# A change to a kernel

A Trainium2 kernel in Tile for eight cores. Each change is traced through the code before it is run; then its result is given, and at the end why.

## The inputs

From the reference program:

~~~python
kernel_name = 'mk_macaron_d1_jaxref_r8_2dfe1f'
_drawn_inputs = setup_float32
def setup_float32(seed: int=0):
    np.random.seed(seed)
    _w = jnp.asarray
    def _L0_attn_setup():
        import jax, jax.numpy as jnp
        import numpy as np
        HEADS = 16
        DIM_HEAD = 64
        SEG = 64
        THETA = 10000.0
        NEG_INF = -1e+30
        def _rotate_half(t):
            t2 = t.reshape(*t.shape[:-1], t.shape[-1] // 2, 2)
            return jnp.stack((-t2[..., 1], t2[..., 0]), axis=-1).reshape(t.shape)
        key = jax.random.key(0)
        ks = jax.random.split(key, 4)
        b, n, d = (2, 512, 128)
        dim_inner = HEADS * DIM_HEAD
        seq = jax.random.normal(ks[0], (b, n, d), dtype=jnp.float32)
        g_norm = jnp.ones((d,), dtype=jnp.float32)
        W_qkv = jax.random.normal(ks[1], (d, 3 * dim_inner), dtype=jnp.float32) * d ** (-0.5)
        W_out = jax.random.normal(ks[2], (dim_inner, d), dtype=jnp.float32) * dim_inner ** (-0.5)
        pm = jax.random.normal(ks[3], (2, HEADS, 16, DIM_HEAD), dtype=jnp.float32) * 0.02
        return {'seq': seq, 'g_norm': g_norm, 'W_qkv': W_qkv, 'W_out': W_out, 'pm': pm}
    _L0_attn_in = _L0_attn_setup()
    def _L0_ffn_setup():
        import jax, jax.numpy as jnp
        import numpy as np
        D_MODEL = 128
        N_EXPERTS = 8
        TOP_K = 2
        HIDDEN = 4 * D_MODEL
        key = jax.random.key(0)
        ks = jax.random.split(key, 6)
        B, S = (2, 256)
        x = jax.random.normal(ks[0], (B, S, D_MODEL), dtype=jnp.float32)
        shared_w1 = jax.random.normal(ks[1], (HIDDEN, D_MODEL), dtype=jnp.float32) * 0.02
        shared_w2 = jax.random.normal(ks[2], (D_MODEL, HIDDEN), dtype=jnp.float32) * 0.02
        experts_w1 = jax.random.normal(ks[3], (N_EXPERTS, HIDDEN, D_MODEL), dtype=jnp.float32) * 0.02
        experts_w2 = jax.random.normal(ks[4], (N_EXPERTS, D_MODEL, HIDDEN), dtype=jnp.float32) * 0.02
        gate_w = jax.random.normal(ks[5], (N_EXPERTS, D_MODEL), dtype=jnp.float32) * 0.02
        return {'x': x, 'shared_w1': shared_w1, 'shared_w2': shared_w2, 'experts_w1': experts_w1, 'experts_w2': experts_w2, 'gate_w': gate_w}
    _L0_ffn_in = _L0_ffn_setup()
    _d = {'L0_attn_seq': _L0_attn_in['seq'], 'L0_attn_g_norm': _L0_attn_in['g_norm'], 'L0_attn_W_qkv': _L0_attn_in['W_qkv'], 'L0_attn_W_out': _L0_attn_in['W_out'], 'L0_attn_pm': _L0_attn_in['pm'], 'L0_ffn_shared_w1': _L0_ffn_in['shared_w1'], 'L0_ffn_shared_w2': _L0_ffn_in['shared_w2'], 'L0_ffn_experts_w1': _L0_ffn_in['experts_w1'], 'L0_ffn_experts_w2': _L0_ffn_in['experts_w2'], 'L0_ffn_gate_w': _L0_ffn_in['gate_w']}
    _x0 = _d['L0_attn_seq']
    _d['L0_attn_seq'] = jax.random.normal(jax.random.fold_in(jax.random.key(0), 1), (8, 256, 128), dtype=_x0.dtype)
    del _x0
    return _d
def setup_float32(seed=0):
    import zlib
    import numpy as np
    out = dict(_drawn_inputs(seed))
    spreads = {'L0_attn_g_norm': (1.0, 0.2)}
    factors = {'L0_attn_pm': 31.897}
    for name, (base, spread) in spreads.items():
        noise = np.random.default_rng([zlib.crc32(name.encode()), seed]).standard_normal(out[name].shape)
        drawn = base * np.exp(spread * noise) if base else spread * noise
        out[name] = jnp.asarray(drawn.astype(out[name].dtype))
    for name, factor in factors.items():
        out[name] = (out[name] * factor).astype(out[name].dtype)
    return out
def setup_inputs():
    return {k: jnp.asarray(v).astype(jnp.bfloat16) for k, v in setup_float32(0).items()}
~~~

## The kernel

This version passes the check below.

~~~python
import numpy as np
import ml_dtypes
import concourse.bass as bass
import concourse.tile as tile
from concourse import mybir
BF = mybir.dt.bfloat16
F32 = mybir.dt.float32
AF = mybir.ActivationFunctionType
OP = mybir.AluOpType
AX = mybir.AxisListType
NEG = -1.0e30
BIG = 3.0e38
EPS_LN = 1e-5
EPS_RMS = float(np.finfo(np.float32).eps)
NWARM = 17
EPS_ATT = EPS_RMS * EPS_LN / (1.0 + EPS_RMS)
ALL = [list(range(8))]
def input_shard_spec():
    return {"L0_attn_seq": (("core_a", "core_b", "hbm"), None, None)}
def _consts():
    p = np.arange(128)
    c = p % 32
    t = np.arange(256)
    inv = 1.0 / (np.float32(10000.0) ** (np.arange(0, 64, 2, dtype=np.float32) / np.float32(64)))
    ang = t[None, :].astype(np.float32) * inv[c][:, None]
    cos, sin = np.cos(ang), np.sin(ang)
    i64 = np.arange(64)
    mask = np.where(i64[None, :] <= (p % 64)[:, None], 0.0, NEG)
    maskT = np.zeros((128, 64))
    maskT[64:] = np.where(i64[:, None] <= i64[None, :], 0.0, NEG)
    idd = np.concatenate([np.eye(64)] * 2)
    lsel = np.zeros((128, 4, 2, 64))
    psel = np.zeros((128, 2, 4, 16))
    dlt = np.zeros((128, 4))
    for seg in range(2):
        for h4 in range(4):
            for g in range(4):
                r = 32 * seg + h4 * 4 + g
                lsel[r, h4, seg] = -1.0
                psel[r, seg, h4] = -1.0
                dlt[r, g] = 1.0
    lsel[64:] = np.eye(64)[:, None, None, :]
    rt = np.zeros((128, 4, 64))
    rt[64:] = maskT[64:, None, :]
    hm = np.zeros((128, 8))
    sm = np.zeros((128, 2))
    for r in range(128):
        hm[r, r // 32] = 1.0
        hm[r, 4 + (r // 16) % 4] = 1.0
        sm[r, r // 64] = 1.0
    parts = [("ident", np.eye(128)), ("hm", hm), ("idd", idd), ("dlt", dlt), ("sm", sm), ("mask", mask), ("cos", cos), ("sin", sin),
             ("lsel", lsel.reshape(128, -1)), ("psel", psel.reshape(128, -1)), ("rt", rt.reshape(128, -1)), ("rt1", rt.reshape(128, -1))]
    off, o = {}, 0
    for n, a in parts:
        off[n] = (o, o + a.shape[1])
        o += a.shape[1]
    arr = np.concatenate([a for _, a in parts], axis=1).astype(ml_dtypes.bfloat16)
    return arr, off
def kernel(tc, ins, outs):
    nc = tc.nc
    with tc.tile_pool(name="w", bufs=1) as wp, tc.tile_pool(name="sb", bufs=1) as sb, \
            tc.tile_pool(name="wk", bufs=2) as wk:
        _body(nc, tc, ins, outs, wp, sb, wk)
def _body(nc, tc, ins, outs, wp, sb, wk):
    pp = tc.psum_pool(name="ps", bufs=1)
    ppool = pp.__enter__()
    ps = dict(n=0, h=[], y=[])
    def banks(h=None, y=None, hl="", yl=""):
        ps["h"], ps["y"] = h or ps["h"], y or ps["y"]
        ps["hl"], ps["yl"] = [int(c) for c in hl], [int(c) for c in yl]
    def bank(kind):
        if ps[kind + "l"]:
            return ps[kind + "l"].pop(0)
        ps[kind].append(ps[kind].pop(0))
        return ps[kind][-1]
    banks(hl="020020420420", yl="456" "6745" "67676767453")
    def ptile(shape, dt, b):
        ps["n"] += 1
        return ppool.tile(shape, dt, name=f"ps{ps['n']}", offset=2048 * b)
    def hps():
        return ptile([128, 2, 512], F32, bank("h"))
    def yps(shape=(128, 512), dt=F32):
        return ptile(list(shape), dt, bank("y"))
    arr, off = _consts()
    NA = off["hm"][1]
    cd = nc.inline_tensor(arr, name="kconst")
    xin = ins["L0_attn_seq"][0].rearrange("(c p) d -> p c d", p=128)
    xbf = sb.tile([128, 2, 128], BF, name="xbf")
    nc.sync.dma_start(out=xbf[:], in_=xin)
    warm = wp.tile([128, 256], BF, name="warm")
    nc.vector.memset(warm[:], 0.0)
    tiny = wp.tile([1, 8], F32, name="tiny")
    nc.scalar.activation(tiny[:, 0:1], warm[0:1, 0:1], AF.Silu)
    cst = wp.tile([128, arr.shape[1]], BF, name="cst")
    nc.scalar.dma_start(out=cst[:, 0:NA], in_=cd[:, 0:NA])
    def C(n, rows=slice(0, 128)):
        a, b = off[n]
        return cst[rows, a:b]
    ident = C("ident")
    gw = wp.tile([8, 128], BF, name="gw")
    nc.scalar.dma_start(out=gw[:], in_=ins["L0_ffn_gate_w"][:, :])
    pmk = wp.tile([16, 1024], BF, name="pmk")
    nc.scalar.dma_start(out=pmk[:].rearrange("p (h d) -> p h d", d=64), in_=ins["L0_attn_pm"][0].rearrange("h p d -> p h d"))
    s1n = wp.tile([128, 4, 128], BF, name="s1n")
    nc.scalar.dma_start(out=s1n[:], in_=ins["L0_ffn_shared_w1"].rearrange("(p c) d -> p c d", c=4))
    s2n = wp.tile([128, 512], BF, name="s2n")
    nc.scalar.dma_start(out=s2n[:], in_=ins["L0_ffn_shared_w2"][:, :])
    w1T, w2T = [], []
    w1d = ins["L0_ffn_experts_w1"].rearrange("e h d -> (e h) d")
    w2d = ins["L0_ffn_experts_w2"].rearrange("e d h -> (e d) h")
    gn = wp.tile([128, 1], BF, name="gn")
    pmv = wp.tile([128, 4, 64], BF, name="pmv")
    def pm_loads():
        for s in range(2):
            nc.gpsimd.dma_start(out=pmv[64 * s:64 * s + 64], in_=ins["L0_attn_pm"][1].rearrange("(g h) p d -> (h p) g d", h=4))
        nc.gpsimd.dma_start(out=gn[:], in_=ins["L0_attn_g_norm"].rearrange("(d o) -> d o", o=1))
    w1t, w2t = [], []
    for lo in range(0, 8, 2):
        w1t.append(wp.tile([128, 1, 1024], BF, name=f"w1_{lo}"))
        w2t.append(wp.tile([128, 4, 256], BF, name=f"w2_{lo}"))
        for r in range(2):
            w1T.append(lambda c, a=w1t[-1], r=r: a[:, 0, r * 512 + c * 128: r * 512 + c * 128 + 128])
            w2T.append(lambda c, b=w2t[-1], r=r: b[:, c, r * 128:(r + 1) * 128])
    for w, k in ((1, 0), (2, 0), (1, 1), (2, 1), (1, 2), (1, 3), (2, 2), (2, 3)):
        if w == 1:
            nc.sync.dma_start_transpose(out=w1t[k][:], in_=w1d[k * 1024:k * 1024 + 1024, :])
        else:
            nc.sync.dma_start_transpose(out=w2t[k][:], in_=w2d[k * 256:k * 256 + 256, :])
    sw1 = wp.tile([128, 4, 128], BF, name="sw1")
    sw2 = wp.tile([128, 4, 128], BF, name="sw2")
    w1T.append(lambda c: sw1[:, c, :])
    w2T.append(lambda c: sw2[:, c, :])
    wq = wp.tile([128, 3072], BF, name="wq")
    nc.sync.dma_start(out=wq[:, 0:2048], in_=ins["L0_attn_W_qkv"][:, 0:2048])
    nc.sync.dma_start(out=cst[:, NA:], in_=cd[:, NA:])
    nc.sync.dma_start(out=wq[:, 2048:3072], in_=ins["L0_attn_W_qkv"][:, 2048:3072])
    wo = wp.tile([128, 8, 128], BF, name="wo")
    nc.sync.dma_start(out=wo[:], in_=ins["L0_attn_W_out"].rearrange("(c p) d -> p c d", p=128))
    mhalf = wp.tile([128, 2], F32, name="mhalf")
    nc.gpsimd.memset(mhalf[:], -0.5)
    mv = wp.tile([128, 2, 8], F32, name="mv")
    nc.gpsimd.memset(mv[:], -BIG)
    lx = wp.tile([128, 2, 16], F32, name="lx")
    nc.gpsimd.memset(lx[:], -BIG)
    lsel, psel = C("lsel").rearrange("p (h j) -> p h j", j=128), C("psel")
    RT = [C(n).rearrange("p (g i) -> p g i", i=64) for n in ("rt", "rt1")]
    m2, vaug = [], []
    for T in range(2):
        c = wp.tile([128, 32], BF, name=f"m2_{T}")
        nc.gpsimd.memset(c[:], 0.0)
        m2.append(c)
        c = wp.tile([128, 16, 65], BF, name=f"vaug{T}")
        nc.gpsimd.memset(c[:, :, 64:65], 1.0)
        vaug.append(c)
    gwT = wp.tile([128, 8], BF, name="gwT")
    def ln_stats(xts, eps):
        n = len(xts)
        mvv = wk.tile([128, 2, 2], F32, name="bnag", tag="bnag")
        sts = []
        for xt in xts:
            st = wk.tile([128, 6], F32, name="bnst", tag="bnst")
            nc.vector.bn_stats(st[:], xt)
            sts.append(st)
        for i in range(n):
            nc.vector.bn_aggr(mvv[:, i], sts[i][:])
        rs = wk.tile([128, 2], F32, name="rs", tag="rs")
        nc.vector.tensor_scalar(mvv[:, 0:n, 1], mvv[:, 0:n, 1], scalar1=eps, scalar2=None, op0=OP.add)
        nc.gpsimd.tensor_tensor(rs[:, 0:n], mvv[:, 0:n, 1], mhalf[:, 0:n], OP.pow)
        return [(mvv[:, i], rs[:, i:i + 1]) for i in range(n)]
    def ln_xn(xt, mr):
        xn = wk.tile([128, 128], BF, name="xn", tag="xn")
        nc.vector.tensor_scalar(xn[:], xt, scalar1=mr[0][:, 0:1], scalar2=mr[1], op0=OP.subtract, op1=OP.mult)
        return xn
    def ln_tr(xn, big=False):
        if big:
            tp = hps()[:, 0, 0:64].bitcast(BF)
        else:
            tp = yps((128, 128), BF)[:]
        nc.tensor.transpose(tp, xn[:], ident)
        return tp
    def ln_evac(dst, tp, scale=None):
        if scale is None:
            nc.vector.tensor_copy(dst, tp)
        else:
            nc.vector.tensor_scalar(dst, tp, scalar1=scale, scalar2=None, op0=OP.mult)
    def gate_pe(xnTs):
        lp = yps()
        for i, x in enumerate(xnTs):
            nc.tensor.matmul(lp[:, i * 8:i * 8 + 8], x, gwT[:], start=True, stop=True, skip_group_check=True)
        return lp
    def gating(lp, Ts):
        n, t0 = len(Ts), Ts[0]
        L = lx[:, t0:t0 + n]
        nc.vector.tensor_copy(L[:, :, 0:8], lp[:, 0:8 * n].rearrange("p (n e) -> p n e", e=8))
        yield
        m8 = wk.tile([128, 2, 8], F32, name="m8", tag="m8")
        for i in range(n):
            nc.vector.max(m8[:, i], L[:, i, 0:8])
        d = wk.tile([128, 2], F32, name="gd", tag="gd")
        nc.gpsimd.tensor_tensor(d[:, 0:n], m8[:, 0:n, 0], m8[:, 0:n, 1], OP.subtract)
        w = wk.tile([128, 2, 8], F32, name="gw2", tag="gw2")
        for i in range(n):
            nc.gpsimd.tensor_scalar(w[:, i], L[:, i, 0:8], scalar1=m8[:, i, 0:1], scalar2=2.0, op0=OP.is_ge, op1=OP.mult)
        nc.gpsimd.tensor_scalar(w[:, 0:n], w[:, 0:n], scalar1=-1.0, scalar2=None, op0=OP.add)
        yield
        nc.vector.tensor_copy(mv[:, t0:t0 + n, 0:2], m8[:, 0:n, 0:2])
        yield
        L2 = wk.tile([128, 2, 16], F32, name="L2", tag="L2")
        for i in range(n):
            nc.vector.match_replace(out=L2[:, i], in_to_replace=mv[:, t0 + i], in_values=L[:, i], imm_value=BIG)
        q = wk.tile([128, 2, 8], F32, name="gq", tag="gq")
        nc.gpsimd.tensor_scalar(q[:, 0:n], L2[:, 0:n, 0:8], scalar1=1.0e38, scalar2=0.25, op0=OP.is_ge, op1=OP.mult)
        nc.gpsimd.tensor_tensor(w[:, 0:n], w[:, 0:n], q[:, 0:n], OP.mult)
        yield
        th = wk.tile([128, 2], F32, name="gp", tag="gp")
        nc.scalar.activation(th[:, 0:n], d[:, 0:n], AF.Tanh, scale=0.5)
        yield
        gt = wk.tile([128, 2, 8], F32, name="gt", tag="gt", bufs=3)
        for i in range(n):
            nc.vector.scalar_tensor_tensor(gt[:, i], w[:, i], th[:, i:i + 1], q[:, i], op0=OP.mult, op1=OP.add)
            gts[Ts[i]] = gt[:, i]
        yield
    def steps(g, n):
        for _ in range(n):
            next(g)
    GROUPS = [(0, 1), (2, 3), (8,), (4, 5), (6, 7)]
    def ffn_h(xnT, es, parts=1):
        n = 4 * len(es)
        hs = wk.tile([128, 8, 128], BF, name="hs", tag="hs", bufs=7)
        if parts == 1:
            hvs = [hps()[:].rearrange("p a (b t) -> p (a b) t", t=128)]
        else:
            b = bank("h")
            hvs = [ptile([128, 4, 128], F32, b + k)[:] for k in range(2)]
        m = n // parts
        for k, hv in enumerate(hvs):
            for i in range(m):
                j = k * m + i
                nc.tensor.matmul(hv[:, i, :], w1T[es[j // 4]](j % 4), xnT, start=True, stop=True)
            nc.scalar.activation(hs[:, k * m:k * m + m], hv[:, 0:m], AF.Silu)
        return hs
    def ffn_y(hs, es, gtf, src, acc, last=None, defer=None, accb=None):
        yp = yps()
        for k, e in enumerate(es):
            for c in range(4):
                nc.tensor.matmul(yp[:, k * 128:(k + 1) * 128], hs[:, k * 4 + c, :], w2T[e](c), start=(k == 0 and c == 0),
                                 stop=True, skip_group_check=True)
        def add(k, e):
            gt = gtf() if callable(gtf) else gtf
            y = yp[:, k * 128:(k + 1) * 128]
            if accb is not None and e % 2:
                if e == 1:
                    nc.vector.tensor_scalar(accb, y, scalar1=gt[:, e:e + 1], scalar2=None, op0=OP.mult)
                else:
                    nc.vector.scalar_tensor_tensor(accb, y, gt[:, e:e + 1], accb, op0=OP.mult, op1=OP.add)
                return
            if accb is not None and e == 8:
                nc.vector.scalar_tensor_tensor(acc, y, 0.5, acc, op0=OP.mult, op1=OP.add)
                nc.vector.tensor_tensor(last, acc, accb, OP.add)
                return
            o = last if (last is not None and e == es[-1]) else acc
            nc.vector.scalar_tensor_tensor(o, y, 0.5 if e == 8 else gt[:, e:e + 1], src if e == 0 else acc, op0=OP.mult, op1=OP.add)
        for k, e in enumerate(es):
            if defer is None:
                add(k, e)
            else:
                defer.append(lambda k=k, e=e: add(k, e))
    hmf = wp.tile([128, 8], F32, name="hmf")
    gnf = wp.tile([128, 1], F32, name="gnf")
    pk = wp.tile([128, 4, 2, 16], BF, name="pk")
    pkb = wp.tile([128, 8, 4, 16], BF, name="pkb")
    pmvb = wp.tile([128, 4, 4, 65], BF, name="pmvb")
    QK = [wp.tile([128, 4, 4, 2, 80], BF, name=f"QK{T}") for T in range(2)]
    pkv = pk[:].rearrange("p g e k -> p (g e) k")
    def consts0():
        pps = yps()
        for g in range(4):
            for e in range(2):
                nc.tensor.matmul(pps[:, (g * 2 + e) * 16:(g * 2 + e) * 16 + 16], pmk[:, g * 256 + e: (g + 1) * 256: 2],
                                 C("ident", slice(0, 16))[:, 0:16], start=True, stop=True)
        nc.vector.tensor_copy(pk[:].rearrange("p a b c -> p (a b c)"), pps[:, 0:128])
        nc.vector.tensor_copy(hmf[:], C("hm"))
    def consts1():
        pm_loads()
        for T in range(2):
            for s in range(2):
                nc.gpsimd.tensor_copy(QK[T][:, :, 2:4, s, 64:80], pk[:])
        for k in range(4):
            nc.gpsimd.tensor_copy(pmvb[:, k, :, 64], hmf[:, 4:8])
    def consts2():
        nc.vector.tensor_scalar(gnf[:], gn[:], scalar1=float((1.0 + EPS_RMS) ** -0.5), scalar2=None, op0=OP.mult)
        for h in range(4):
            nc.vector.tensor_scalar(pkb[:, :, h, :], pkv, scalar1=hmf[:, h:h + 1], scalar2=None, op0=OP.mult)
    def consts3(x, eng):
        eng.tensor_scalar(pmvb[:, :, x, 0:64], pmv[:], scalar1=hmf[:, 4 + x:5 + x], scalar2=None, op0=OP.mult)
    every = [sb.tile([128, 8, 128], BF, name=f"every{T}") for T in range(2)]
    o = outs[0].rearrange("r (c a b) d -> c r a (b d)", c=2, a=16)
    x3, x3b = ([sb.tile([128, 128], F32, name=f"x3{n}_{T}") for T in range(2)] for n in "ab")
    xfT = [sb.tile([128, 128], BF, name=f"xfT_{T}") for T in range(2)]
    yo = [sb.tile([128, 128], BF, name=f"yo{T}") for T in range(2)]
    xaT = [sb.tile([128, 128], BF, name=f"xaT{T}") for T in range(2)]
    x2 = [sb.tile([128, 128], F32, name=f"x2_{T}") for T in range(2)]
    st8 = [dict() for _ in range(2)]
    def qk_pe(T, u, split=False):
        if split:
            hvs = [yps()[:].rearrange("p (b t) -> p b t", t=128) for _ in range(2)]
        else:
            hp = hps()
            hvs = [hp[:, k].rearrange("p (b t) -> p b t", t=128) for k in range(2)]
        qs = wk.tile([128, 8, 128], BF, name="qs", tag="qs", bufs=3)
        st8[T]["qs", u] = qs
        for w in range(2):
            ra = wk.tile([128, 8, 128], BF, name=f"r{w}", tag=f"r{w}")
            st8[T]["r", u, w] = ra
        for k in range(2):
            g = 2 * u + k
            for j, (base, e) in enumerate(((0, 0), (0, 1), (1024, 0), (1024, 1))):
                nc.tensor.matmul(hvs[k][:, j, :], wq[:, base + g * 256 + e: base + (g + 1) * 256: 2], xaT[T][:], start=True, stop=True)
            if split:
                nc.scalar.copy(qs[:, 4 * k:4 * k + 4], hvs[k])
        if not split:
            nc.scalar.copy(qs[:], hp[:].rearrange("p a (b t) -> p (a b) t", t=128))
    def rope_mul(T, u, w, eng=None, part=(0, 8)):
        a, b = part
        cs = C(("cos", "sin")[w])[:, T * 128:(T + 1) * 128].unsqueeze(1).to_broadcast([128, b - a, 128])
        (eng or nc.vector).tensor_tensor(st8[T]["r", u, w][:, a:b], st8[T]["qs", u][:, a:b], cs, OP.mult)
    def rope_add(T, u, w, eng):
        dst = QK[T][:, 2 * u:2 * u + 2].rearrange("p g j s k -> p (g j) s k")[:, :, :, 0:64]
        a, b = (st8[T]["r", u, i][:].rearrange("p j (s k) -> p j s k", k=64) for i in range(2))
        eng.tensor_tensor(dst[:, w::2], a[:, w::2], b[:, 1 - w::2], OP.add if w else OP.subtract)
    def v_pe(T):
        for n in range(2):
            yp = yps()
            nc.tensor.matmul(yp[:], xaT[T][:], wq[:, 2048 + n * 512: 2048 + (n + 1) * 512], start=True, stop=True)
            nc.scalar.copy(vaug[T][:, 8 * n:8 * n + 8, 0:64], yp[:].rearrange("p (b d) -> p b d", d=64))
    def hd(pair, h4):
        return pair[h4 // 2][:, h4 % 2]
    def s_mask(T):
        pr = [hps(), hps()]
        st8[T]["s"] = pr
        for h4 in range(4):
            Sv = hd(pr, h4)[:, 0:320].rearrange("p (g k) -> p g k", k=80)
            nc.tensor.matmul(Sv[:, :, 0:64], ident, C("mask").unsqueeze(1).to_broadcast([128, 4, 64]), start=True, stop=True, skip_group_check=True)
    def s_main(T, u):
        pr = st8[T]["s"]
        for g in (2 * u, 2 * u + 1):
            for e in range(2):
                for h4 in range(4):
                    r = slice(32 * h4, 32 * h4 + 32)
                    Sv = hd(pr, h4)[:, 0:320].rearrange("p (g k) -> p g k", k=80)
                    for s in range(2):
                        nc.tensor.matmul(Sv[s * 64:s * 64 + 64, g, :], QK[T][r, g, e, s, 0:64], QK[T][r, g, 2 + e, s, :],
                                         start=False, stop=True, skip_group_check=True, tile_position=(32 * h4, 64 * s))
    def s_max(T, i):
        nc.vector.tensor_reduce(m2[T][:, 8 * i:8 * i + 8], st8[T]["s"][i][:, :, 0:320].rearrange("p a (g k) -> p a g k", k=80), AX.X, OP.max)
    def m_t(T):
        mt = yps()
        for s in range(2):
            nc.tensor.matmul(mt[32 * s:32 * s + 32, 0:64], m2[T][64 * s:64 * s + 64], C("idd")[64 * s:64 * s + 64], start=True, stop=True,
                             skip_group_check=True, tile_position=(64 * s, 32 * s))
        nc.vector.tensor_tensor(RT[T][0:64], mt[0:64, 0:64].unsqueeze(1).to_broadcast([64, 4, 64]),
                                C("dlt", slice(0, 64)).unsqueeze(2).to_broadcast([64, 4, 64]), OP.mult)
    def st_pk(T):
        avt = yps()
        st8[T]["ta"] = avt
        for g in range(4):
            for e in range(2):
                for s in range(2):
                    nc.tensor.matmul(avt[64 * s:64 * s + 64, g * 64:(g + 1) * 64], pkb[:, 2 * g + e].rearrange("p a b -> p (a b)"), QK[T][:, g, e, s, 0:64],
                                     start=(g == 0 and e == 0), stop=True, skip_group_check=True, tile_position=(0, 64 * s))
    def st_main(T, i):
        hp = hps()
        st8[T]["t", i] = hp
        for g in range(4):
            for e in range(2):
                for k in range(2):
                    r = slice(64 * i + 32 * k, 64 * i + 32 * k + 32)
                    for s in range(2):
                        nc.tensor.matmul(hp[s * 64:s * 64 + 64, k, g * 64:(g + 1) * 64], QK[T][r, g, 2 + e, s, 0:64], QK[T][r, g, e, s, 0:64],
                                         start=(g == 0 and e == 0), stop=True, skip_group_check=True, tile_position=(64 * i + 32 * k, 64 * s))
    def st_sub(T):
        nc.tensor.matmul(st8[T]["ta"][:, 0:256], psel, RT[T], start=False, stop=True, skip_group_check=True)
        for h4 in range(4):
            nc.tensor.matmul(st8[T]["t", h4 // 2][:, h4 % 2, 0:256], lsel[:, h4], RT[T], start=False, stop=True, skip_group_check=True)
    def exps(T):
        ex = wk.tile([128, 4, 256], BF, name="at", tag="at")
        apm = wk.tile([128, 256], BF, name="apm", tag="apm")
        nc.scalar.activation(apm[:], st8[T]["ta"][:, 0:256], AF.Exp, scale=0.125)
        for k in range(2):
            for i in range(2):
                nc.scalar.activation(ex[:, 2 * i:2 * i + 2, k * 128:k * 128 + 128], st8[T]["t", i][:, :, k * 128:k * 128 + 128], AF.Exp, scale=0.125)
        st8[T]["e"] = (ex, apm)
    def av_pe(T, i):
        ex, apm = st8[T]["e"]
        hp = hps()
        st8[T]["av", i] = hp
        for k in range(2):
            g = 2 * i + k
            for s in range(2):
                nc.tensor.matmul(hp[s * 64:s * 64 + 64, k, 0:260], apm[64 * s:64 * s + 64, g * 64:(g + 1) * 64],
                                 pmvb[64 * s:64 * s + 64, g].rearrange("p a b -> p (a b)"), start=True, stop=True,
                                 skip_group_check=True, tile_position=(64 * s, 64 * s))
        for k in range(2):
            g = 2 * i + k
            for h4 in range(4):
                for s in range(2):
                    nc.tensor.matmul(hp[s * 64:s * 64 + 64, k, h4 * 65:(h4 + 1) * 65], ex[s * 64:s * 64 + 64, h4, g * 64:(g + 1) * 64],
                                     vaug[T][s * 64:s * 64 + 64, 4 * g + h4, :], start=False, stop=True,
                                     skip_group_check=True, tile_position=(64 * s, 64 * s))
    def o_norm(T, gp):
        O = wk.tile([128, 8, 64], BF, name="O", tag="O", bufs=4)
        st8[T]["O", gp] = O
        v4 = st8[T]["av", gp][:, :, 0:260].rearrange("p a (h d) -> p a h d", d=65)
        rc = wk.tile([128, 2, 4], F32, name="rc", tag="rc")
        nc.vector.reciprocal(rc[:], v4[:, :, :, 64])
        nc.vector.tensor_tensor(O[:].rearrange("p (a h) d -> p a h d", h=4), v4[:, :, :, 0:64],
                                rc[:].unsqueeze(3).to_broadcast([128, 2, 4, 64]), OP.mult)
    def o_t(T, hf, eng=None):
        tp = yps((128, 4, 128), BF)
        ot = wk.tile([128, 4, 128], BF, name="ot", tag="ot", bufs=4)
        st8[T]["ot", hf] = ot
        Of = st8[T]["O", hf][:].rearrange("p g d -> p (g d)")
        for c in range(4):
            nc.tensor.transpose(tp[:, c, :], Of[:, c * 128:(c + 1) * 128], ident)
        if eng is None:
            nc.scalar.copy(ot[:], tp[:])
        else:
            eng.tensor_copy(ot[:], tp[:])
    def w_out(T, half):
        if half == 0:
            st8[T]["wp"] = yps()
        for c in range(4 * half, 4 * half + 4):
            nc.tensor.matmul(st8[T]["wp"][:, 0:128], st8[T]["ot", half][:, c % 4, :], wo[:, c, :], start=(c == 0), stop=(c == 7))
    def fill(n, w=256, dst=None):
        st = dst is None
        if st:
            dst = yps()[:, 0:w]
        for _ in range(n):
            nc.tensor.matmul(dst, warm[:, 0:128], warm[:, 0:w], start=st, stop=True, skip_group_check=True)
    E = mybir.EngineType
    gts = [None, None]
    x1 = [sb.tile([128, 128], F32, name=f"x1_{T}") for T in range(2)]
    xnT = [sb.tile([128, 128], BF, name=f"xnT_{T}") for T in range(2)]
    with tc.manual_schedule(engines={E.PE, E.Activation, E.DVE, E.Pool}):
        fill(16)
        mr = [ln_stats([xbf[:, T, :]], EPS_LN)[0] for T in range(2)]
        hq = [[], []]
        dfr = []
        def y1(T, k, defer=False):
            ffn_y(*hq[T][k], gts[T], xbf[:, T, :], x1[T][:], defer=dfr if defer else None)
        def h1(T, k):
            hq[T].append((ffn_h(xnT[T][:], GROUPS[k]), GROUPS[k]))
        gps = yps()
        nc.tensor.matmul(gps[:, 0:8], gw[:, :], C("ident", slice(0, 8))[:, 0:8], start=True, stop=True)
        xn = ln_xn(xbf[:, 0, :], mr[0])
        tp = ln_tr(xn, True)
        nc.vector.tensor_copy(gwT[:], gps[:, 0:8])
        ln_evac(xnT[0][:], tp)
        fill(4, 128)
        xn = ln_xn(xbf[:, 1, :], mr[1])
        h1(0, 0)
        ln_evac(xnT[1][:], ln_tr(xn, True))
        consts0()
        lps = gate_pe([xnT[T][:] for T in range(2)])
        ga = gating(lps, [0, 1])
        steps(ga, 3)
        h1(1, 0)
        swp = []
        for nat in (lambda c: s1n[:, c, :], lambda c: s2n[:, c::4]):
            tp = yps((128, 4, 128), BF)
            for c in range(4):
                nc.tensor.transpose(tp[:, c, :], nat(c), ident)
            swp.append(tp)
        nc.vector.tensor_copy(sw1[:], swp[0][:])
        steps(ga, 2)
        nc.vector.tensor_copy(sw2[:], swp[1][:])
        steps(ga, 1)
        h1(0, 1)
        h1(1, 1)
        y1(0, 0)
        h1(0, 2)
        y1(1, 0)
        h1(0, 3)
        y1(0, 1)
        consts1()
        h1(0, 4)
        h1(1, 2)
        y1(0, 2)
        consts2()
        y1(0, 3)
        for k in range(4):
            consts3(k, nc.vector)
        h1(1, 3)
        y1(0, 4)
        mr0, = ln_stats([x1[0][:]], EPS_ATT)
        h1(1, 4)
        nc.scalar.activation(tiny[:, 1:2], hq[1][4][0][0:1, 7, 0:1], AF.Exp)
        y1(1, 1)
        y1(1, 2)
        xn0 = ln_xn(x1[0][:], mr0)
        y1(1, 3)
        y1(1, 4)
        tp0 = ln_tr(xn0)
        nc.scalar.activation(xaT[0][:], tp0, AF.Copy, scale=gnf[:, 0:1])
        banks(hl="0224024" "0246" "24" "06" "4242424242", yl="67" "4" "76" "7" "6" "67" "0" "1" "6" "0" "7" "2" "0" "1" "6" "7" "0" "1" "6" "7" "0" "7" "1",
              h=[2, 4], y=[6, 7, 0, 1])
        mvv = wk.tile([128, 2, 2], F32, name="bnag", tag="bnag")
        st = wk.tile([128, 6], F32, name="bnst", tag="bnst")
        rs = wk.tile([128, 2], F32, name="rs", tag="rs")
        nc.vector.bn_stats(st[:], x1[1][:])
        nc.vector.bn_aggr(mvv[:, 0], st[:])
        nc.vector.tensor_scalar(mvv[:, 0:1, 1], mvv[:, 0:1, 1], scalar1=EPS_ATT, scalar2=None, op0=OP.add)
        nc.gpsimd.tensor_tensor(rs[:, 0:1], mvv[:, 0:1, 1], mhalf[:, 0:1], OP.pow)
        qk_pe(0, 0, split=True)
        rope_mul(0, 0, 0, part=(0, 4))
        rope_mul(0, 0, 1, part=(0, 4))
        xn1 = ln_xn(x1[1][:], (mvv[:, 0], rs[:, 0:1]))
        qk_pe(0, 1)
        tp1 = ln_tr(xn1)
        nc.scalar.activation(xaT[1][:], tp1, AF.Copy, scale=gnf[:, 0:1])
        qk_pe(1, 0)
        rope_mul(0, 0, 0, part=(4, 8))
        rope_mul(0, 0, 1, part=(4, 8))
        rope_add(0, 0, 0, nc.gpsimd)
        rope_add(0, 0, 1, nc.vector)
        v_pe(0)
        rope_mul(0, 1, 0)
        rope_mul(0, 1, 1)
        rope_mul(1, 0, 1, eng=nc.gpsimd)
        rope_add(0, 1, 0, nc.vector)
        rope_add(0, 1, 1, nc.vector)
        s_mask(0)
        qk_pe(1, 1)
        s_main(0, 0)
        fill(3, 192, dst=st8[0]["s"][0][:, 0, 320:512])
        s_main(0, 1)
        st_pk(0)
        rope_mul(1, 0, 0)
        rope_add(1, 0, 0, nc.gpsimd)
        rope_add(1, 0, 1, nc.gpsimd)
        s_max(0, 0)
        s_max(0, 1)
        st_main(0, 0)
        m_t(0)
        st_main(0, 1)
        st_sub(0)
        exps(0)
        rope_mul(1, 1, 0)
        rope_mul(1, 1, 1)
        rope_add(1, 1, 1, nc.vector)
        rope_add(1, 1, 0, nc.vector)
        v_pe(1)
        av_pe(0, 0)
        s_mask(1)
        s_main(1, 0)
        s_main(1, 1)
        o_norm(0, 0)
        av_pe(0, 1)
        s_max(1, 0)
        o_t(0, 0)
        o_norm(0, 1)
        s_max(1, 1)
        st_main(1, 0)
        st_pk(1)
        o_t(0, 1)
        w_out(0, 0)
        m_t(1)
        st_main(1, 1)
        w_out(0, 1)
        st_sub(1)
        nc.vector.tensor_tensor(x2[0][:], st8[0]["wp"][:, 0:128], x1[0][:], OP.add)
        exps(1)
        nc.scalar.activation(tiny[:, 2:3], st8[1]["e"][0][0:1, 3, 255:256], AF.Silu)
        mr0, = ln_stats([x2[0][:]], EPS_LN)
        xn0 = ln_xn(x2[0][:], mr0)
        ccm = tc.collective(replica_groups=ALL, shared_outs=[every[0][:], every[1][:]], sems=2)
        cc = ccm.__enter__()
        hq = [[], []]
        LATE = [(0, 1), (2, 3), (4, 5), (6, 7), (8,)]
        def h2(T, k, parts=1):
            hq[T].append((ffn_h(xfT[T][:], LATE[k], parts), LATE[k]))
        def y2(T, k, defer=None):
            ffn_y(*hq[T][k], lambda: gts[T], x2[T][:], x3[T][:], last=yo[T][:] if k == 4 else None, defer=defer, accb=x3b[T][:])
        dy = []
        def flush(n=100):
            for f in dy[:n]:
                f()
            del dy[:n]
        av_pe(1, 0)
        av_pe(1, 1)
        tp0 = ln_tr(xn0)
        ln_evac(xfT[0][:], tp0)
        o_norm(1, 0)
        h2(0, 0, 2)
        o_norm(1, 1)
        h2(0, 1)
        o_t(1, 0, nc.vector)
        o_t(1, 1, nc.vector)
        lp = gate_pe([xfT[0][:]])
        ga = gating(lp, [0])
        steps(ga, 3)
        h2(0, 2)
        w_out(1, 0)
        steps(ga, 2)
        w_out(1, 1)
        nc.vector.tensor_tensor(x2[1][:], st8[1]["wp"][:, 0:128], x1[1][:], OP.add)
        mr1, = ln_stats([x2[1][:]], EPS_LN)
        steps(ga, 1)
        h2(0, 3)
        y2(0, 0, dy)
        h2(0, 4)
        flush(2)
        xn1 = ln_xn(x2[1][:], mr1)
        y2(0, 1, dy)
        flush(1)
        y2(0, 2, dy)
        tp1 = ln_tr(xn1)
        ln_evac(xfT[1][:], tp1)
        y2(0, 3, dy)
        lp = gate_pe([xfT[1][:]])
        h2(1, 0, 2)
        ga = gating(lp, [1])
        for _ in range(4):
            steps(ga, 1)
            flush(1)
        steps(ga, 1)
        h2(1, 1)
        flush(1)
        steps(ga, 1)
        flush()
        y2(0, 4)
        inc0 = cc.remote_dma_broadcast_einops(every[0][:], yo[0][:], remote_sem=cc.sems[0], repeat="R (a b) f -> S (R a) b f", sizes=dict(a=16))
        h2(1, 2)
        y2(1, 0)
        h2(1, 3)
        y2(1, 1)
        h2(1, 4)
        y2(1, 2)
        y2(1, 3)
        y2(1, 4)
        inc1 = cc.remote_dma_broadcast_einops(every[1][:], yo[1][:], remote_sem=cc.sems[1], repeat="R (a b) f -> S (R a) b f", sizes=dict(a=16))
        cc.wait_inc(cc.sems[0], inc0, acquire=[every[0][:]])
        nc.sync.dma_start(out=o[0], in_=every[0][:].rearrange("q b f -> q (b f)"))
        cc.wait_inc(cc.sems[1], inc1, acquire=[every[1][:]])
        nc.sync.dma_start(out=o[1], in_=every[1][:].rearrange("q b f -> q (b f)"))
        ccm.__exit__(None, None, None)
        pp.__exit__(None, None, None)
~~~

## The check

Each version is built for the chip and then run in the instruction-level simulator with its race detector on. The run must end, and the outputs must be finite and agree with the reference within bounds. A version can fail by a data race, a semaphore race, a deadlock, NaN or inf, wrong values, a read of memory that it has not written, or a refusal by the build. The simulator fills memory that was never written with NaN and refuses most reads of bytes that still belong to an earlier tile. Tile gives a tile its slot at its first write; tiles of one tag take their slots in the order in which the code first writes them, while other ready work may be reordered; a deadlock over slots is found when the kernel is built.

## Change 1, to the kernel above

~~~diff
--- before.py
+++ after.py
@@ -99,6 +99,8 @@
     ident = C("ident")
     gw = wp.tile([8, 128], BF, name="gw")
     nc.scalar.dma_start(out=gw[:], in_=ins["L0_ffn_gate_w"][:, :])
+    gn = wp.tile([128, 1], BF, name="gn")
+    nc.scalar.dma_start(out=gn[:], in_=ins["L0_attn_g_norm"].rearrange("(d o) -> d o", o=1))
     pmk = wp.tile([16, 1024], BF, name="pmk")
     nc.scalar.dma_start(out=pmk[:].rearrange("p (h d) -> p h d", d=64), in_=ins["L0_attn_pm"][0].rearrange("h p d -> p h d"))
     s1n = wp.tile([128, 4, 128], BF, name="s1n")
@@ -108,12 +110,10 @@
     w1T, w2T = [], []
     w1d = ins["L0_ffn_experts_w1"].rearrange("e h d -> (e h) d")
     w2d = ins["L0_ffn_experts_w2"].rearrange("e d h -> (e d) h")
-    gn = wp.tile([128, 1], BF, name="gn")
     pmv = wp.tile([128, 4, 64], BF, name="pmv")
     def pm_loads():
         for s in range(2):
             nc.gpsimd.dma_start(out=pmv[64 * s:64 * s + 64], in_=ins["L0_attn_pm"][1].rearrange("(g h) p d -> (h p) g d", h=4))
-        nc.gpsimd.dma_start(out=gn[:], in_=ins["L0_attn_g_norm"].rearrange("(d o) -> d o", o=1))
     w1t, w2t = [], []
     for lo in range(0, 8, 2):
         w1t.append(wp.tile([128, 1, 1024], BF, name=f"w1_{lo}"))
@@ -483,13 +483,11 @@
         h1(0, 3)
         y1(0, 1)
         consts1()
+        consts2()
         h1(0, 4)
         h1(1, 2)
         y1(0, 2)
-        consts2()
         y1(0, 3)
-        for k in range(4):
-            consts3(k, nc.vector)
         h1(1, 3)
         y1(0, 4)
         mr0, = ln_stats([x1[0][:]], EPS_ATT)
@@ -498,10 +496,14 @@
         y1(1, 1)
         y1(1, 2)
         xn0 = ln_xn(x1[0][:], mr0)
-        y1(1, 3)
-        y1(1, 4)
+        dfr = []
+        y1(1, 3, True)
+        y1(1, 4, True)
         tp0 = ln_tr(xn0)
-        nc.scalar.activation(xaT[0][:], tp0, AF.Copy, scale=gnf[:, 0:1])
+        dfr[0]()
+        ln_evac(xaT[0][:], tp0, gnf[:, 0:1])
+        for f in dfr[1:]:
+            f()
         banks(hl="0224024" "0246" "24" "06" "4242424242", yl="67" "4" "76" "7" "6" "67" "0" "1" "6" "0" "7" "2" "0" "1" "6" "7" "0" "1" "6" "7" "0" "7" "1",
               h=[2, 4], y=[6, 7, 0, 1])
         mvv = wk.tile([128, 2, 2], F32, name="bnag", tag="bnag")
@@ -514,6 +516,7 @@
         qk_pe(0, 0, split=True)
         rope_mul(0, 0, 0, part=(0, 4))
         rope_mul(0, 0, 1, part=(0, 4))
+        fill(6, 256, dst=ptile([128, 256], F32, 5)[:])
         xn1 = ln_xn(x1[1][:], (mvv[:, 0], rs[:, 0:1]))
         qk_pe(0, 1)
         tp1 = ln_tr(xn1)
@@ -530,6 +533,8 @@
         rope_add(0, 1, 0, nc.vector)
         rope_add(0, 1, 1, nc.vector)
         s_mask(0)
+        for k in range(4):
+            consts3(k, nc.vector)
         qk_pe(1, 1)
         s_main(0, 0)
         fill(3, 192, dst=st8[0]["s"][0][:, 0, 320:512])
~~~

### Trace

1. The hunks, in order.
   (a) `gn` and its load move from `pm_loads` on the gpsimd queue to the scalar queue, after `gw`.
   (b) The old `gn` lines go.
   (c) `consts2()` moves up to directly follow `consts1()`, and the four `consts3` calls leave this place.
   (d) `y1(1, 3)` and `y1(1, 4)` are deferred through a fresh `dfr`. `xaT[0]` is made by `ln_evac` on VectorE with scalar `gnf`, where ScalarE made it before, and it falls between the first deferred add and the other three.
   (e) A new `fill(6, 256, dst=ptile([128, 256], F32, 5)[:])` touches PSUM bank 5.
   (f) `consts3` for k = 0..3 now follows `s_mask(0)` and writes `pmvb`.

2. Hunks (a) and (b): does `gn` keep one writer before its first read? The tile is created once as `[128, 1]` BF and loaded by `nc.scalar.dma_start(out=gn[:], ...)`, a plain copy of 128 elements with no cast and no transpose. The only reader is `consts2`, whose first line multiplies `gn[:]` into `gnf`. That reader comes much later in the code, and Tile makes it wait on the load. `pm_loads` keeps its two `pmv` loads. Closed.

3. Hunk (c): does the earlier `consts2` have its sources? It reads `pkv`, a view of `pk`, and `hmf`. `consts0` writes both on VectorE, before `steps(ga, 3)`. The `pkb` slots are filled for h = 0, 1, 2, 3 with `hmf[:, h:h+1]`. The first reader of `pkb` is `st_pk(0)`, far below. The first reader of `gnf` is the new `ln_evac`, also below. The reads of `pk` by the gpsimd copies in `consts1` share it with reads only. Nothing is lost.

4. Hunk (d): which list do the lambdas enter, and with which bindings? `y1` names `dfr` from the enclosing function, so rebinding `dfr = []` before the call is seen. `y1(1, 3, True)` runs `GROUPS[3] = (4, 5)` and appends two entries. `y1(1, 4, True)` runs `(6, 7)` and appends two more. Each lambda holds its own `k` and `e`, and `add` closes over the `yp` of its own call. `gts[1]` is passed as a value and was set by the gating steps. The adds then run for experts 4, 5, 6 and 7 on `x1[1]`, the same order as before. All four are issued before `nc.vector.bn_stats(st[:], x1[1][:])`.

5. Still (d): could the new VectorE order form a cycle? TensorE issues the products of groups 3 and 4, then the transpose of `xn0`. `xn0` comes from a VectorE instruction ahead of the deferred adds. `dfr[0]()` waits for a finished product and `ln_evac` waits for the transpose. No TensorE instruction before that transpose waits on a deferred add. `ln_evac` takes one PSUM tensor, a `[128, 1]` F32 scalar and an SBUF bf16 output, which is a legal VectorE form. No cycle.

6. The bank lists: is any pop count changed? The first-phase y list is `456`, `6745`, `67676767453`, 18 entries. The uses are: opening fill 4, `gps` 5, second fill 6, `consts0` 6, gate 7, `swp` 4 and 5; then `y1` in issue order 6, 7, 6, 7, 6, 7, 6, 7, 4, 5; then `tp0` 3. That makes 18. So `y1(1, 3)` stands in bank 4, `y1(1, 4)` in bank 5, and `tp0` in bank 3. The new `ptile` call names bank 5 itself and pops nothing, so the second-phase lists are not shifted.

7. Hunk (f): is `pmvb[:, :, x, 0:64]` written before its reader? The sole reader is `av_pe(0, 0)`, which follows `exps(0)`, and `consts3` precedes both. Its sources `pmv` and `hmf` were written earlier. VectorE then goes on to `rope_mul(1, 0, 0)` and `s_max(0, 0)`. The waited-on `pmv` loads depend on nothing after them. Closed.

8. Hunk (e): who held bank 5 last, and is that tile finished? The last holder was the `yp` of `y1(1, 4)`. Its readers are `dfr[2]` and `dfr[3]`, issued before the fill. Tile can therefore give the region to the new tile after those reads. The next user of banks 4 and 5 is the second tile of `s_mask(0)`, which is issued after the fill. Neither an engine collision nor a cycle over the slot appears.

9. What does the fill do to the bytes of its new tile? In `fill`, `st = dst is None`, so a supplied `dst` gives `st = False` and all six matmuls have `start=False`. The tile has no earlier write. In the Trainium skill, PSUM page, a matmul without the first flag adds where the written bit is set and overwrites where it is clear; the bits belong to the physical bank and outlive a tensor. So the state of the bits decides.

10. The bits of bank 5: `y1(1, 4)` runs eight matmuls. The one at k = 0, c = 0 has `start=True`, which clears the whole bank and sets columns 0..127. For k = 1 the matmuls at columns 128..255 have `start=False`, find clear bits, overwrite and set them. Columns 0..255 on all 128 partitions end with bits set. VectorE reads leave the bits alone. No matmul writes bank 5 between there and the fill: the split `qk_pe(0, 0)` takes banks 6 and 7, and `tp0` takes bank 3.

11. So the first of the six matmuls covers exactly columns 0..255, where every bit is set. It reads the old sums of `y1(1, 4)`, adds zero from `warm` and writes them back. The new tile's bytes are read before this tile has written them, while they still hold the earlier tile's data.

12. Does the older call `fill(3, 192, dst=st8[0]["s"][0][:, 0, 320:512])` differ? There `s_mask` first runs a `start=True` matmul on the same tile and bank. That clears the bits of columns 320..511, so its first fill overwrites. The new call has no such matmul before it.

13. Would values suffer? The old sums are finite, zero is added, and nothing reads the new tile. No NaN or wrong output follows; the only issue is the read itself. Whether the simulator applies its ownership test to the accumulating read of a matmul is not shown in the printed lines, and that leaves some room for a pass.

14. Weighing: the moves of `gn`, `consts2`, `consts3` and the deferred adds all close. One fault remains, and it occurs on every schedule, because TensorE's order is fixed: the first bank 5 fill accumulates onto a previous tile's bytes with bits set. The forecast is a refused read of another tile's data at that matmul. The alternative is a pass, should the accumulating read go unchecked.

Verdict before the run: it reads memory that it has not written, or goes out of bounds (chance of passing: 23 in 100).

### Result

The version read memory that it had not written, or went out of bounds.

~~~text
concourse.bass_interp.WorkerFailure: Worker process crashed during simulation: 1 (exit code 1), 2 (exit code 1), 3 (exit code 1), 4 (exit code 1), 5 (exit code 1), 6 (exit code 1), 7 (exit code 1), 8 (exit code 1)
Worker 1 raised RuntimeError: Attempt to read data for psum tensor ps33_542 (id: 33) accessed memory that's potentially conflicting with
- ps29_502 (line 79, id: 29)
(The other workers' errors are in this exception's `raised`, and on stderr.)
~~~

## Trying a fix

Steps 9 to 11 found this fault. The message's psum tensor ps33_542 is the `ptile([128, 256], F32, 5)` of the new `fill`, and ps29_502 is the `yp` of `y1(1, 4)` in bank 5. The repair makes this fill start its own accumulation; the later `s_mask`-backed fill stays.

~~~diff
--- before.py
+++ after.py
@@ -432,8 +432,7 @@
         for c in range(4 * half, 4 * half + 4):
             nc.tensor.matmul(st8[T]["wp"][:, 0:128], st8[T]["ot", half][:, c % 4, :], wo[:, c, :], start=(c == 0), stop=(c == 7))
-    def fill(n, w=256, dst=None):
-        st = dst is None
-        if st:
-            dst = yps()[:, 0:w]
+    def fill(n, w=256, dst=None, st=False):
+        if dst is None:
+            st, dst = True, yps()[:, 0:w]
         for _ in range(n):
             nc.tensor.matmul(dst, warm[:, 0:128], warm[:, 0:w], start=st, stop=True, skip_group_check=True)
@@ -517,5 +516,5 @@
         rope_mul(0, 0, 0, part=(0, 4))
         rope_mul(0, 0, 1, part=(0, 4))
-        fill(6, 256, dst=ptile([128, 256], F32, 5)[:])
+        fill(6, 256, dst=ptile([128, 256], F32, 5)[:], st=True)
         xn1 = ln_xn(x1[1][:], (mvv[:, 0], rs[:, 0:1]))
         qk_pe(0, 1)
~~~

With `start=True` all six matmuls overwrite columns 0..255, so none reads the bytes of ps29. Clearing bank 5's bits harms nobody: `dfr[2]` and `dfr[3]` read data before the fill, and `s_mask(0)` opens its own group later. The other callers keep their flags, and no bank pop changes. A pass is likely; the remaining risk is a fault hidden behind the early stop, in the moved `consts3` or the deferred adds. Chance of passing: 91 in 100.

The patched version passed the check.

The pass confirms that the accumulating read was what stopped the run, and that nothing it hid fails the check; the patched version was not run on a chip. The patch cures the fault: all six matmuls now overwrite, and no order is added. It gives up no part of the change and no overlap. The moved loads, `consts2`, `consts3` and the deferred adds passed together with it, so no hunk is proven alone.

## Why change 1 failed

The rule that decides is the one step 9 takes from the PSUM page of the Trainium skill: a matmul without the first flag adds where the written bit is set. Before the change no fill touched bank 5 after `y1(1, 4)`; its next matmul was in `s_mask(0)`, with `start=True`.

Only the checker objects: `warm` is zero and nothing uses the filled values.

The trace in hindsight. The forecast was right. Steps 9 to 11 decided it.

Step 7 is false in "The sole reader is `av_pe(0, 0)`": `av_pe(0, 1)`, `av_pe(1, 0)` and `av_pe(1, 1)` read `pmvb` too. `av_pe(0, 0)` is the first, so its closing holds.

Step 8 is false in "The next user of banks 4 and 5 is the second tile of `s_mask(0)`": after 6 and 7 the y list gives 4 to `tp1`, so that holds for bank 5 alone.

Step 10 is false where it says that the k = 1 matmuls "find clear bits, overwrite and set them": only the one at c = 0 does, and those at c = 1 to 3 find the bits set and add. Columns 0..255 still end with their bits set, so its conclusion holds.

The 18 pops of step 6 recount correctly. The result settles step 13's doubt: the accumulating read is checked for ownership.

To carry over. When a matmul, a warm-up one included, is pointed at a newly made PSUM tile, check that the first matmul on that tile in each bank and 32-partition quadrant has `start=True`; otherwise find which earlier matmul left written bits set in those columns of the bank.
